# A change to a kernel

A Trainium2 kernel in Tile for eight cores. Each change is traced through the code before it is run; then its result is given, and at the end why.

## The inputs

From the reference program:

~~~python
kernel_name = 'mk_hybrid_d1_jaxref_r8_80ab53'
~~~

The reference program's inputs, by name, type and shape, before any split over the cores:

~~~text
L0_attn_a_x: bfloat16 [2, 1024, 128]
L0_attn_a_Wq: bfloat16 [128, 128]
L0_attn_a_Wk: bfloat16 [128, 128]
L0_attn_a_Wv: bfloat16 [128, 128]
L0_attn_a_Wo: bfloat16 [128, 128]
L0_attn_b_W_in: bfloat16 [128, 136]
L0_attn_b_b_in: bfloat16 [136]
L0_attn_b_W_g: bfloat16 [136, 8]
L0_attn_b_b_g: bfloat16 [8]
L0_attn_b_W_out: bfloat16 [136, 128]
L0_attn_b_b_out: bfloat16 [128]
L0_ffn_gate_w: bfloat16 [16, 128]
L0_ffn_gate_bias: bfloat16 [16]
L0_ffn_gate_proj: bfloat16 [16, 176, 128]
L0_ffn_up_proj: bfloat16 [16, 176, 128]
L0_ffn_down_proj: bfloat16 [16, 128, 176]
L0_ffn_shared_gate_w: bfloat16 [352, 128]
L0_ffn_shared_up_w: bfloat16 [352, 128]
L0_ffn_shared_down_w: bfloat16 [128, 352]
~~~

## The kernel

This version passes the check below. Parts that the changes do not touch are left out, as marked.

~~~python
import numpy as np
import ml_dtypes
import concourse.bass as bass
from concourse import mybir
from concourse.libnrt import get_dma_mask_from_physical, logical_to_physical_core_id
F32 = mybir.dt.float32
F16 = mybir.dt.float16
BF16 = mybir.dt.bfloat16
ALU = mybir.AluOpType
ACTF = mybir.ActivationFunctionType
NCH = 22
NC2 = 11
NSH = 4
PSH = 88
UEV = (2, 4, 6)
CWP = (1, 2, 4, 5)
STREAM_LAG = 2
def input_shard_spec():
    return {"L0_attn_a_x": ("core_a", None, None)}
def _rope_tab(tok):
    fr = 1.0 / 10000.0 ** (np.arange(0, 8, 2, dtype=np.float64) / 8)
    ang = np.asarray(tok, np.float64)[..., None] * fr
    c, s = np.cos(ang), np.sin(ang)
    tab = np.zeros(ang.shape[:-1] + (16,))
    tab[..., 0:8:2] = c
    tab[..., 1:8:2] = c
    tab[..., 8:16:2] = -s
    tab[..., 9:16:2] = s
    return tab.astype(np.float32)
def _consts():
    p = np.arange(128)
    kv = _rope_tab(p[:, None] * 8 + np.arange(8)[None, :]).reshape(128, 128)
    own = np.zeros((8, 128, 40), np.float32)
    for r in range(8):
        q = r % 4
        own[r, :, 0:16] = _rope_tab(q * 128 + p)
        own[r, :, 16:32] = _rope_tab(512 + q * 128 + p)
        own[r, :, 32 + r] = 1.0
    ident = np.eye(128)
    cen = np.eye(128) - 1.0 / 128
    head = p // 8
# ... lines 42 to 47 left out
def kernel(tc, ins, outs):
# ... lines 49 to 54 left out
    with (
# ... lines 56 to 58 left out
        tc.sbuf_pool(name="wk", bufs=2) as wk,
        tc.psum_pool(name="pw", bufs=4) as pw,
        tc.psum_pool(name="pm", bufs=2) as pm,
        tc.psum_pool(name="py", bufs=2) as py,
    ):
        V, S, G, T = nc.vector, nc.scalar, nc.gpsimd, nc.tensor
        def ps_w(shape, dt=F32):
            return pw.tile(shape, dt, name="w", tag="w")
        def ps_m(shape, dt=F32):
            return pm.tile(shape, dt, name="m", tag="m")
        def ps_y(shape, dt=F32):
            return py.tile(shape, dt, name="y", tag="y")
        out_s = sb.tile([128, 8, 2, 128], BF16, name="out_s")
        ex_a = sb.tile([8, 8, 2], F32, name="ex_a")
        ex_b = sb.tile([8, 8, 2], F32, name="ex_b")
        S.preload_act_table_set("sqrt_and_others")
        pid = nc.sync.partition_id()
        r4 = pid % 4
        def load(q, shape, src, nm, dt=BF16):
            t = sb.tile(shape, dt, name=nm)
            q.dma_start(out=t[:], in_=src)
            return t
        w3 = sb.tile([128, 3, 128], BF16, name="w3")
# ... lines 82 to 86 left out
        sg_n = load(nc.scalar, [PSH, NSH, 128], ins["L0_ffn_shared_gate_w"].rearrange("(p c) h -> p c h", c=NSH), "sg_n")
        su_n = load(nc.scalar, [PSH, NSH, 128], ins["L0_ffn_shared_up_w"].rearrange("(p c) h -> p c h", c=NSH), "su_n")
        xo = load(nc.sync, [128, 2, 128], x[0].rearrange("(s t) h -> t s h", s=2)[bass.ds(r4 * 128, 128)], "xo")
        own = load(nc.sync, [128, 40], own_d[bass.ds(pid * 128, 128), :], "own", F32)
        wo = load(nc.gpsimd, [128, 128], ins["L0_attn_a_Wo"][:, :], "wo")
        gw = load(nc.gpsimd, [16, 128], ins["L0_ffn_gate_w"][:, :], "gw")
        gbias = load(nc.gpsimd, [128, 16], ins["L0_ffn_gate_bias"][:].partition_broadcast(128), "gbias")
        gt_n = sb.tile([128, 2, NC2, 128], BF16, name="gt_n")
        up_n = sb.tile([128, 2, NC2, 128], BF16, name="up_n")
        dn_n = sb.tile([128, 2, 8, 176], BF16, name="dn_n")
# ... lines 97 to 106 left out
        win = load(nc.gpsimd, [128, 136], ins["L0_attn_b_W_in"][:, :], "win")
        wg = load(nc.gpsimd, [128, 8], ins["L0_attn_b_W_g"][0:128, :], "wg")
        wg8 = load(nc.gpsimd, [8, 8], ins["L0_attn_b_W_g"][128:136, :], "wg8")
        wout = load(nc.gpsimd, [128, 128], ins["L0_attn_b_W_out"][0:128, :], "wout")
        wout8 = load(nc.gpsimd, [8, 128], ins["L0_attn_b_W_out"][128:136, :], "wout8")
        bin_c = load(nc.gpsimd, [128, 1], ins["L0_attn_b_b_in"][0:128].unsqueeze(1), "bin_c")
        bin8 = load(nc.gpsimd, [8, 1], ins["L0_attn_b_b_in"][128:136].unsqueeze(1), "bin8")
        bg8 = load(nc.gpsimd, [8, 1], ins["L0_attn_b_b_g"][:].unsqueeze(1), "bg8")
        bout = load(nc.gpsimd, [1, 128], ins["L0_attn_b_b_out"][:].unsqueeze(0), "bout")
        cb = pack[:, 0:208].bitcast(BF16)
        tkv = pack[:, 208:336].rearrange("p (n c) -> p n c", n=8)
        ident = cb[:, 0:128]
        cen = cb[:, 128:256]
        m128 = cb[:, 256:384]
        m16 = cb[:, 384:400]
        tb = cb[:, 400:416]
        G.memset(out_s[:], 0.0)
        V.memset(ex_a[:], 0.0)
        V.memset(ex_b[:], 0.0)
        ET = mybir.EngineType
        with (
            tc.collective(
                replica_groups=[list(range(8))], sems=4, shared_outs=[out_s[:], ex_a[:], ex_b[:]]
            ) as cc,
            tc.manual_schedule(engines={ET.PE, ET.DVE, ET.Activation, ET.Pool}),
        ):
            mhalf = sb.tile([128, 1], F32, name="mhalf")
            V.memset(mhalf[:], -0.5)
            eps5 = sb.tile([128, 1], F32, name="eps5")
            V.memset(eps5[:], 1e-5)
            ones1 = sb.tile([1, 128], F16, name="ones1")
            V.memset(ones1[:], 1.0)
            zer = sb.tile([8, 128], F32, name="zer")
            V.memset(zer[:], 0.0)
            s5 = [sb.tile([8, 2, 5], F32, name="s5a"), sb.tile([8, 2, 5], F32, name="s5b")]
            V.memset(s5[0][:], 0.0)
            g8 = [sb.tile([128, 2, 8], F32, name=f"g8_{i}") for i in range(3)]
            for t in g8:
                V.memset(t[:], -1e30)
            vo = sb.tile([128, 8, 129], F16, name="vo")
            V.memset(vo[:, :, 128:129], 1.0)
            xT = sb.tile([128, 8, 128], BF16, name="xT")
# ... lines 149 to 151 left out
            ident16 = sb.tile([128, 128], F16, name="ident16")
            S.copy(out=ident16[:], in_=ident)
            ident32 = sb.tile([128, 128], F32, name="ident32")
# ... lines 155 to 159 left out
            wkv = sb.tile([128, 3, 128], F16, name="wkv")
            wq = sb.tile([128, 2, 128], F16, name="wq")
            S.copy(out=wkv[:, 1, 0::2], in_=pwc[:, 1, 1::2])
            S.copy(out=wkv[:, 1, 1::2], in_=pwc[:, 1, 0::2])
            def stats(src, n, nm):
                st = sb.tile([128, n, 6], F32, name="st" + nm)
                for i in range(n):
                    V.bn_stats(out=st[:, i, :], in_=src[:, i, :])
                d = sb.tile([128, n], F32, name="d" + nm)
                V.tensor_tensor(d[:], st[:, :, 1], st[:, :, 4], ALU.subtract)
                V.scalar_tensor_tensor(out=d[:], in0=d[:], scalar=0.25, in1=d[:], op0=ALU.mult, op1=ALU.mult)
                m = sb.tile([128, n], F32, name="m2" + nm)
                V.tensor_tensor(m[:], st[:, :, 2], st[:, :, 5], ALU.add)
                V.scalar_tensor_tensor(out=d[:], in0=m[:], scalar=1.0 / 128, in1=d[:], op0=ALU.mult, op1=ALU.add)
                rs = sb.tile([128, n], F32, name="rs" + nm)
# ... lines 175 to 180 left out
            tkr = sb.tile([128, 8, 16], F32, name="tkr")
            V.tensor_tensor(tkr[:], tkv, rskv[:].unsqueeze(2).to_broadcast([128, 8, 16]), ALU.mult)
            gT = sb.tile([128, NCH + NSH, 128], BF16, name="gT")
            uT = sb.tile([128, NCH + NSH, 128], BF16, name="uT")
            dT = sb.tile([128, NCH + NSH, 128], BF16, name="dT")
            def evac(dst, src, e):
                if e is S:
                    S.copy(out=dst, in_=src)
                else:
                    V.tensor_copy(out=dst, in_=src)
            def tr_block(dst, src, a, c0, c1, e):
                pt = ps_w([128, 8, 128], BF16)
                for c in range(c0, c1):
                    T.transpose(pt[:, c - c0, :], src[:, c, :], ident)
                evac(dst[:, a * NC2 + c0 : a * NC2 + c1, :], pt[:, 0 : c1 - c0, :], e)
            k16 = sb.tile([128, 8, 128], F16, name="k16")
            vk = ps_y([128, 129])
            def kv_mm(n):
                pk = ps_w([128, 3, 128])
                T.matmul(pk[:].rearrange("p a b -> p (a b)"), lhsT=xT[:, n, :], rhs=wkv[:].rearrange("p a b -> p (a b)"), start=True, stop=True)
                return pk
            t12 = [sb.tile([128, 4, 2, 128], F16, name=f"t12_{h}") for h in range(2)]
            ks = [sb.tile([128, 4, 128], F16, name=f"ks_{h}") for h in range(2)]
            def kv_ev(n, pk):
                V.tensor_tensor(
                    t12[n // 4][:, n % 4, :, :].rearrange("p a (h e) -> p a h e", e=8),
                    pk[:, 0:2, :].rearrange("p a (h e) -> p a h e", e=8),
                    tkr[:, n, :].rearrange("p (a e) -> p a e", a=2).unsqueeze(2).to_broadcast([128, 2, 16, 8]),
                    ALU.mult,
                )
                S.activation(vo[:, n, 0:128], pk[:, 2, :], ACTF.Copy, scale=rskv[:, n : n + 1])
            xoT = sb.tile([128, 2, 128], BF16, name="xoT")
# ... lines 213 to 226 left out
            for n in range(4):
                T.matmul(vk[:], lhsT=k16[:, n, :], rhs=vo[:, n, :], start=(n == 0), stop=False)
# ... lines 229 to 231 left out
            for n in range(4, 8):
                T.matmul(vk[:], lhsT=k16[:, n, :], rhs=vo[:, n, :], start=False, stop=(n == 7))
            V.reciprocal(rso[:], rso[:])
            tor = sb.tile([128, 2, 16], F32, name="tor")
# ... lines 236 to 239 left out
            q12 = sb.tile([128, 2, 2, 128], F16, name="q12")
# ... lines 241 to 250 left out
            qs = sb.tile([128, 2, 128], F16, name="qs")
            V.tensor_tensor(qs[:], q12[:, :, 0, :], q12[:, :, 1, :], ALU.add)
            V.tensor_scalar(qs[:], qs[:], 0.0, None, ALU.max)
            m16s = sb.tile([128, 144], F16, name="m16s")
# ... lines 255 to 266 left out
            qT = sb.tile([128, 2, 128], F16, name="qT")
# ... lines 268 to 272 left out
            den = sb.tile([128, 2, 16], F32, name="den")
            V.tensor_scalar(den[:], pn[:, :, 128:144], 1e-6 / 1024, None, ALU.add)
            V.reciprocal(den[:], den[:])
            at = sb.tile([128, 2, 128], F16, name="at")
# ... lines 277 to 285 left out
            atT = sb.tile([128, 2, 128], F16, name="atT")
# ... lines 287 to 291 left out
            x1 = sb.tile([128, 2, 128], F32, name="x1")
            V.tensor_tensor(x1[:], pa[:], xo[:], ALU.add)
            gwT = sb.tile([128, 16], F32, name="gwT")
            b2 = sb.tile([128, 16], F32, name="b2")
            def gate_weights():
                pg = ps_m([128, 16], BF16)
                T.transpose(pg[:], gw[:], ident[0:16, 0:16])
                V.tensor_copy(out=gwT[:], in_=pg[:])
                V.tensor_scalar(b2[:], gbias[:], 0.5, None, ALU.add)
            wfold = sb.tile([128, 136], F16, name="wfold")
            hb = sb.tile([8, 1], F32, name="hb")
            bs32 = sb.tile([8, 1], F32, name="bs32")
            bo = sb.tile([1, 128], F16, name="bo")
            def fold_recur():
                pwi = ps_m([128, 136], BF16)
                T.transpose(pwi[:, 0:128], win[:, 0:128], ident)
                winT = sb.tile([128, 128], BF16, name="winT")
                S.copy(out=winT[:], in_=pwi[:, 0:128])
                yield
                pwi8 = ps_m([8, 128], BF16)
                T.transpose(pwi8[:], win[:, 128:136], ident)
                winT8 = sb.tile([8, 128], BF16, name="winT8")
                S.copy(out=winT8[:], in_=pwi8[:])
                yield
                pf = ps_m([128, 128 + 8])
                T.matmul(pf[:, 0:128], lhsT=winT[:], rhs=wout[:], start=True, stop=True)
                T.matmul(pf[:, 128:136], lhsT=winT[:], rhs=wg[:], start=True, stop=False)
                T.matmul(pf[:, 128:136], lhsT=winT8[:], rhs=wg8[:], start=False, stop=True)
                S.copy(out=wfold[:], in_=pf[:])
                yield
                pb = ps_m([8, 136])
                T.matmul(pb[0:8, 0:1], lhsT=wg[:], rhs=bin_c[:], start=True, stop=False)
                T.matmul(pb[0:8, 0:1], lhsT=wg8[:], rhs=bin8[:], start=False, stop=True)
                T.matmul(pb[0:1, 8:136], lhsT=bin_c[:], rhs=wout[:], start=True, stop=True)
                yield
                V.tensor_tensor(hb[:], pb[0:8, 0:1], bg8[:], ALU.add)
                V.tensor_tensor(bo[:], pb[0:1, 8:136], bout[:], ALU.add)
                G.tensor_scalar(hb[:], hb[:], 0.5, None, ALU.mult)
                G.tensor_copy(out=bs32[:], in_=bin8[:])
                yield
            def layernorm(src, dst, n):
                st = wk.tile([128, 2, 6], F32, name="lst", tag="lst")
                mv = wk.tile([128, 2, 2], F32, name="lmv", tag="lmv")
                ve = wk.tile([128, 2], F32, name="lve", tag="lve")
                for i in range(n):
                    V.bn_stats(out=st[:, i, :], in_=src[:, i, :])
                for i in range(n):
                    V.bn_aggr(out=mv[:, i, :], in_=st[:, i, :])
                V.tensor_scalar(ve[:, 0:n], mv[:, 0:n, 1], 1e-5, None, ALU.add)
                G.tensor_tensor(ve[:, 0:n], ve[:, 0:n], mhalf[:].to_broadcast([128, n]), ALU.pow)
                yield
                for i in range(n):
                    V.tensor_scalar(dst[:, i, :], src[:, i, :], mv[:, i, 0:1], ve[:, i : i + 1], ALU.subtract, ALU.mult)
                yield
            def prep(xin, n, gi, H):
                g8t = g8[gi]
                xn = wk.tile([128, 2, 128], F32, name="xn", tag="xn")
                yield from layernorm(xin, xn, n)
                pt = ps_m([128, n, 128])
                for i in range(n):
                    T.transpose(pt[:, i, :], xn[:, i, :], ident32[:])
                xh = wk.tile([128, n, 128], F16, name="xh", tag=f"xh{n}")
                S.copy(out=xh[:], in_=pt[:])
                xf = wk.tile([128, n, 128], F32, name="xf", tag=f"xf{n}")
                V.tensor_copy(out=xf[:], in_=pt[:])
                for i in range(n):
                    H[i]["xh"] = xh[:, i, :]
                yield
                pl = ps_m([128, n, 16])
                for i in range(n):
                    T.matmul(pl[:, i, :], lhsT=xf[:, i, :], rhs=gwT[:], start=True, stop=True)
                t = wk.tile([128, 2, 16], F32, name="t", tag="t")
                S.activation(t[:, 0:n, :], pl[:], ACTF.Tanh, scale=0.5)
                yield
                sf = wk.tile([128, 2, 16], F32, name="sf", tag="sf")
                V.scalar_tensor_tensor(out=sf[:, 0:n, :], in0=t[:, 0:n, :], scalar=0.5, in1=b2[:].unsqueeze(1).to_broadcast([128, n, 16]), op0=ALU.mult, op1=ALU.add)
                s1 = wk.tile([128, 2, 16], F32, name="s1", tag="s1")
                G.tensor_scalar(s1[:, 0:n, :], t[:, 0:n, :], 1.0, None, ALU.add)
                prs = sf[:, 0:n, :].rearrange("p s (g b) -> p (s g) b", b=2)
                hi = wk.tile([128, 2, 4, 2], F32, name="hi", tag="hi")
                hif = hi[:, 0:n].rearrange("p s g a -> p (s g a)")
                V.tensor_tensor(hif, prs[:, :, 0], prs[:, :, 1], ALU.max)
                pp = wk.tile([128, 2, 4, 2], F32, name="pp", tag="pp")
                ppf = pp[:, 0:n].rearrange("p s g a -> p (s g a)")
                V.tensor_tensor(ppf, prs[:, :, 0], prs[:, :, 1], ALU.add)
                pmx = wk.tile([128, 2, 4], F32, name="pmx", tag="pmx")
                V.tensor_tensor(pmx[:, 0:n], pp[:, 0:n, :, 0], pp[:, 0:n, :, 1], ALU.max)
                hs = wk.tile([128, 2, 4], F32, name="hs", tag="hs")
# ... lines 380 to 382 left out
                v8 = wk.tile([128, 2, 8], F32, name="v8", tag="v8")
                for i in range(n):
                    V.max(out=v8[:, i, :], in_=g8t[:, i, :])
                tm = wk.tile([128, 2, 16], F32, name="tm", tag="tm")
# ... lines 387 to 395 left out
                v8b = wk.tile([128, 2, 8], F32, name="v8b", tag="v8b")
                for i in range(n):
                    V.max(out=v8b[:, i, :], in_=tm[:, i, :])
                sm = wk.tile([128, 2], F32, name="sm", tag="sm")
# ... lines 400 to 406 left out
                cwx = wk.tile([128, 2, 16, 16], F16, name="cwx", tag="cwx")
# ... lines 408 to 414 left out
                cwb = wk.tile([128, n, 2, 128], F16, name="cwb", tag=f"cwb{n}")
# ... lines 416 to 419 left out
            GROUPS = [(NCH, NCH + NSH, PSH)]
            GROUPS += [(a * NC2 + c, a * NC2 + min(c + 4, NC2), 128) for a in range(2) for c in range(0, NC2, 4)]
            def head(h, gi):
# ... lines 423 to 431 left out
                sg = wk.tile([128, 4, 128], F16, name="sg", tag="sg", bufs=4)
                S.activation(sg[0:P, 0:n, :], pg[0:P, 0:n, :], ACTF.Silu)
                ac = wk.tile([128, 4, 128], F16, name="ac", tag="ac", bufs=10)
                if gi in UEV:
                    u16 = wk.tile([128, 4, 128], F16, name="u16", tag="u16", bufs=3)
# ... lines 437 to 441 left out
            def weight(h, gi, ac):
                if gi == 0:
                    return
                c0, c1, P = GROUPS[gi]
                E = G if gi in CWP else V
                cwa = h["cwb"][:, c0 // NC2, :]
                E.tensor_tensor(ac[:, 0 : c1 - c0, :], ac[:, 0 : c1 - c0, :], cwa.unsqueeze(1).to_broadcast([128, c1 - c0, 128]), ALU.mult)
            def tail(h, gi, ac):
                c0, c1, P = GROUPS[gi]
                if gi == 0:
                    h["y"] = ps_y([128, 128])
                for c in range(c0, c1):
                    T.matmul(
                        h["y"][:], lhsT=ac[0:P, c - c0, :], rhs=dT[0:P, c, :],
                        start=(gi == 0 and c == c0), stop=(gi == len(GROUPS) - 1 and c == c1 - 1),
                    )
            sides = []
            def advance(k=1):
                for _ in range(k):
                    for g in list(sides):
                        try:
                            next(g)
                        except StopIteration:
                            sides.remove(g)
            def run_ffn(H, done, k, extra=None):
                todo = [(h, gi) for h in range(len(H)) for gi in range(len(GROUPS))]
                wait_w, wait_t = [], []
                step = 0
                while todo or wait_w or wait_t:
                    if extra:
                        extra(step)
                    ready_t = [e for e in wait_t if e[0] <= step]
                    if todo:
                        h, gi = todo[0]
                        while "xh" not in H[h]:
                            advance()
                        todo.pop(0)
                        ac = head(H[h], gi)
                        wait_w.append((h, gi, ac))
                    if not todo:
                        while wait_w and "cwb" not in H[wait_w[0][0]]:
                            advance()
                    keep = 1 if todo else 0
                    m = 0
                    while len(wait_w) > keep and m < 3 and (wait_w[0][1] == 0 or "cwb" in H[wait_w[0][0]]):
                        h, gi, ac = wait_w.pop(0)
                        weight(H[h], gi, ac)
                        wait_t.append((step + 1, h, gi, ac))
                        m += 1
                    for e in ready_t:
                        wait_t.remove(e)
                        _, h, gi, ac = e
                        tail(H[h], gi, ac)
                        if gi == len(GROUPS) - 1:
                            done(h)
                    advance(k)
                    step += 1
            LP = [None, None]
            x1p = [None, None]
            x2 = [None, None]
            def recur(y, i):
                xin = sb.tile([128, 1, 128], F32, name=f"x1p_{i}")
                x1p[i] = xin
                V.tensor_tensor(xin[:, 0, :], y[:], x1[:, i, :], ALU.add)
                xn = wk.tile([128, 1, 128], F16, name="xnb", tag="xnb")
                yield from layernorm(xin, xn, 1)
                pt = ps_m([128, 128], F16)
                T.transpose(pt[:], xn[:, 0, :], ident16[:])
                xnT = wk.tile([128, 128], F16, name="xnT", tag="xnT")
                S.copy(out=xnT[:], in_=pt[:])
                yield
                pz = ps_m([8, 2, 128])
                T.matmul(pz[:, 0, :], lhsT=wfold[:, 128:136], rhs=xnT[:], start=True, stop=True)
                T.matmul(pz[:, 1, :], lhsT=win[:, 128:136], rhs=xnT[:], start=True, stop=True)
                tg = wk.tile([8, 128], F32, name="tg", tag="tg")
                S.activation(tg[:], pz[:, 0, :], ACTF.Tanh, bias=hb[:], scale=0.5)
                yield
                g = wk.tile([8, 128], F32, name="g", tag="g")
                V.tensor_scalar(g[:], tg[:], 0.5, 0.5, ALU.mult, ALU.add)
                og = wk.tile([8, 128], F32, name="og", tag="og")
                V.tensor_scalar(og[:], tg[:], -0.5, 0.5, ALU.mult, ALU.add)
                V.scalar_tensor_tensor(out=og[:], in0=pz[:, 1, :], scalar=bs32[:], in1=og[:], op0=ALU.add, op1=ALU.mult)
                lp = wk.tile([8, 128, 2], F32, name="lp", tag="lp")
                V.tensor_tensor_scan(out=lp[:, :, 0], data0=g[:], data1=zer[:], initial=1.0, op0=ALU.mult, op1=ALU.add)
                V.tensor_tensor_scan(out=lp[:, :, 1], data0=g[:], data1=og[:], initial=0.0, op0=ALU.mult, op1=ALU.add)
                LP[i] = lp
                yield
                ex = (ex_a, ex_b)[i]
                inc = cc.remote_dma_broadcast_einops(ex[:], lp[:, 127, :], remote_sem=cc.sems[i], repeat="R p f -> S p R f")
                cc.wait_inc(cc.sems[i], inc, acquire=[ex[:]])
                for _ in range(EXW[i]):
                    yield
                s = s5[i]
                if i == 1:
                    G.tensor_copy(out=s[:, :, 0], in_=s5[0][:, :, 4])
                for b in range(2):
                    V.tensor_tensor_scan(
                        out=s[:, b, 1:5], data0=ex[:, 4 * b : 4 * b + 4, 0], data1=ex[:, 4 * b : 4 * b + 4, 1],
                        initial=0.0 if i == 0 else s[:, b, 0:1], op0=ALU.mult, op1=ALU.add,
                    )
                si = wk.tile([8, 1], F32, name="si", tag="si")
                jk = wk.tile([8, 2, 4], F32, name="jk", tag="jk")
                V.scalar_tensor_tensor(
                    out=jk[:], in0=s[:, :, 0:4], scalar=1.0,
                    in1=own[0:8, 32:40].rearrange("p (a b) -> p a b", a=2),
                    op0=ALU.mult, op1=ALU.mult, accum_out=si[:],
                )
                stt = wk.tile([8, 128], F16, name="stt", tag="stt")
                V.scalar_tensor_tensor(out=stt[:], in0=lp[:, :, 0], scalar=si[:], in1=lp[:, :, 1], op0=ALU.mult, op1=ALU.add)
                po = ps_m([128, 128])
                T.matmul(po[:], lhsT=xnT[:], rhs=wfold[:, 0:128], start=True, stop=False)
                T.matmul(po[:], lhsT=ones1[:], rhs=bo[:], start=False, stop=False)
                T.matmul(po[:], lhsT=stt[:], rhs=wout8[:], start=False, stop=True)
                yield
                t = sb.tile([128, 1, 128], F32, name=f"x2_{i}")
                V.tensor_tensor(t[:, 0, :], po[:], xin[:, 0, :], ALU.add)
                x2[i] = t
                yield from prep(t, 1, 1 + i, [H2[i]])
            o16 = [None, None]
            def send(i):
                for arm in tc.SwitchCoreId([mybir.EngineType.Pool]):
                    rank = arm.logical % 8
                    base = arm.logical - rank
                    phys = logical_to_physical_core_id(base, arm.node_id_4)
                    mask = get_dma_mask_from_physical(int(arm) % 128, phys)
                    cc.remote_dma(
                        out_s[:, rank, i, :], o16[i][:], remote_sem=cc.sems[2 + i],
                        pid=phys % 8, routing_id=arm.pa.rid, dma_engine_mask=mask,
                    )
                    if rank == 0:
                        tot = 0
                        for rr in range(8):
                            p2 = logical_to_physical_core_id(base + rr, arm.node_id_4)
                            tot += bin(get_dma_mask_from_physical(p2, phys)).count("1")
                        cc.wait_inc(cc.sems[2 + i], tot, acquire=[out_s[:, :, i, :]])
                for b in range(2):
                    (nc.sync if b == 0 else nc.scalar).dma_start(
                        out=out[b, i * 512 : (i + 1) * 512, :].rearrange("(r p) h -> p r h", p=128),
                        in_=out_s[:, 4 * b : 4 * b + 4, i, :],
                    )
            H1 = [{}, {}]
            H2 = [{}, {}]
            EXW = (4, 4)
            P1 = prep(x1, 2, 0, H1)
            next(P1)
            gate_weights()
            tr_block(uT, up_n[:, 0], 0, 6, NC2, S)
# ... lines 589 to 591 left out
            def more_weights(step):
# ... lines 593 to 608 left out
                if step == 7:
                    tr_block(dT, dnv[1], 1, 6, NC2, V)
                    sides.append(fold_recur())
            def done1(h):
                sides.append(recur(H1[h]["y"], h))
            def done2(h):
                o16[h] = sb.tile([128, 128], BF16, name=f"o16_{h}")
                V.tensor_tensor(o16[h][:], H2[h]["y"][:], x2[h][:, 0, :], ALU.add)
                send(h)
            run_ffn(H1, done1, 2, more_weights)
            run_ffn(H2, done2, 2)
~~~

## The check

Each version is built for the chip and then run in the instruction-level simulator with its race detector on. The run must end, and the outputs must be finite and agree with the reference within bounds. A version can fail by a data race, a semaphore race, a deadlock, NaN or inf, wrong values, a read of memory that it has not written, or a refusal by the build. The simulator fills memory that was never written with NaN and refuses most reads of bytes that still belong to an earlier tile. Tile gives a tile its slot at its first write; tiles of one tag take their slots in the order in which the code first writes them, while other ready work may be reordered; a deadlock over slots is found when the kernel is built. The race detector takes semaphore waits and drains, with what follows from them, as order. Queue order serves between TensorE's matmuls and transposes, except in the row-tile case below; on another engine it does not order a compute instruction's write after an earlier compute instruction's read, whatever the distance. It also counts as data races, when nothing orders them, two engines on one PSUM bank and 32-partition quadrant, reads included; two matmuls from different row tiles of one tiling mode into one bank and quadrant; and two Pool instructions in which different Q7 cores both read or both write the same 16 partitions, the cores being counted from each operand's start partition. A wait on an engine's compute instruction covers its earlier compute instructions. Most reads of SBUF or PSUM bytes last written under another tensor's name are refused, padding included.

## Change 1, to the kernel above

~~~diff
--- before.py
+++ after.py
@@ -33,8 +33,8 @@
     own = np.zeros((8, 128, 40), np.float32)
     for r in range(8):
         q = r % 4
-        own[r, :, 0:16] = _rope_tab(q * 128 + p)
-        own[r, :, 16:32] = _rope_tab(512 + q * 128 + p)
+        own[r, :, 0:16] = _rope_tab(q * 256 + p)
+        own[r, :, 16:32] = _rope_tab(q * 256 + 128 + p)
         own[r, :, 32 + r] = 1.0
     ident = np.eye(128)
     cen = np.eye(128) - 1.0 / 128
@@ -59,7 +59,8 @@
         tc.sbuf_pool(name="wk", bufs=2) as wk,
         tc.psum_pool(name="pw", bufs=4) as pw,
         tc.psum_pool(name="pm", bufs=2) as pm,
-        tc.psum_pool(name="py", bufs=2) as py,
+        tc.psum_pool(name="py", bufs=1) as py,
+        tc.psum_pool(name="pd", bufs=1) as pd,
     ):
         V, S, G, T = nc.vector, nc.scalar, nc.gpsimd, nc.tensor
         def ps_w(shape, dt=F32):
@@ -69,8 +70,7 @@
         def ps_y(shape, dt=F32):
             return py.tile(shape, dt, name="y", tag="y")
         out_s = sb.tile([128, 8, 2, 128], BF16, name="out_s")
-        ex_a = sb.tile([8, 8, 2], F32, name="ex_a")
-        ex_b = sb.tile([8, 8, 2], F32, name="ex_b")
+        ex = sb.tile([8, 8, 2], F32, name="ex")
         S.preload_act_table_set("sqrt_and_others")
         pid = nc.sync.partition_id()
         r4 = pid % 4
@@ -86,7 +86,7 @@
         nc.sync.dma_start(out=w3[:, 0, :], in_=ins["L0_attn_a_Wq"][:, :])
         sg_n = load(nc.scalar, [PSH, NSH, 128], ins["L0_ffn_shared_gate_w"].rearrange("(p c) h -> p c h", c=NSH), "sg_n")
         su_n = load(nc.scalar, [PSH, NSH, 128], ins["L0_ffn_shared_up_w"].rearrange("(p c) h -> p c h", c=NSH), "su_n")
-        xo = load(nc.sync, [128, 2, 128], x[0].rearrange("(s t) h -> t s h", s=2)[bass.ds(r4 * 128, 128)], "xo")
+        xo = load(nc.sync, [128, 2, 128], x[0, bass.ds(r4 * 256, 256), :].rearrange("(s t) h -> t s h", s=2), "xo")
         own = load(nc.sync, [128, 40], own_d[bass.ds(pid * 128, 128), :], "own", F32)
         wo = load(nc.gpsimd, [128, 128], ins["L0_attn_a_Wo"][:, :], "wo")
         gw = load(nc.gpsimd, [16, 128], ins["L0_ffn_gate_w"][:, :], "gw")
@@ -111,8 +111,10 @@
         wout8 = load(nc.gpsimd, [8, 128], ins["L0_attn_b_W_out"][128:136, :], "wout8")
         bin_c = load(nc.gpsimd, [128, 1], ins["L0_attn_b_b_in"][0:128].unsqueeze(1), "bin_c")
         bin8 = load(nc.gpsimd, [8, 1], ins["L0_attn_b_b_in"][128:136].unsqueeze(1), "bin8")
-        bg8 = load(nc.gpsimd, [8, 1], ins["L0_attn_b_b_g"][:].unsqueeze(1), "bg8")
-        bout = load(nc.gpsimd, [1, 128], ins["L0_attn_b_b_out"][:].unsqueeze(0), "bout")
+        bro = sb.tile([128, 144], BF16, name="bro")
+        nc.gpsimd.dma_start(out=bro[:, 0:128], in_=ins["L0_attn_b_b_out"][:].partition_broadcast(128))
+        nc.gpsimd.dma_start(out=bro[:, 128:136], in_=ins["L0_attn_b_b_g"][:].partition_broadcast(128))
+        nc.gpsimd.dma_start(out=bro[:, 136:144], in_=ins["L0_attn_b_b_in"][128:136].partition_broadcast(128))
         cb = pack[:, 0:208].bitcast(BF16)
         tkv = pack[:, 208:336].rearrange("p (n c) -> p n c", n=8)
         ident = cb[:, 0:128]
@@ -121,12 +123,11 @@
         m16 = cb[:, 384:400]
         tb = cb[:, 400:416]
         G.memset(out_s[:], 0.0)
-        V.memset(ex_a[:], 0.0)
-        V.memset(ex_b[:], 0.0)
+        V.memset(ex[:], 0.0)
         ET = mybir.EngineType
         with (
             tc.collective(
-                replica_groups=[list(range(8))], sems=4, shared_outs=[out_s[:], ex_a[:], ex_b[:]]
+                replica_groups=[list(range(8))], sems=3, shared_outs=[out_s[:], ex[:]]
             ) as cc,
             tc.manual_schedule(engines={ET.PE, ET.DVE, ET.Activation, ET.Pool}),
         ):
@@ -134,13 +135,18 @@
             V.memset(mhalf[:], -0.5)
             eps5 = sb.tile([128, 1], F32, name="eps5")
             V.memset(eps5[:], 1e-5)
-            ones1 = sb.tile([1, 128], F16, name="ones1")
-            V.memset(ones1[:], 1.0)
             zer = sb.tile([8, 128], F32, name="zer")
             V.memset(zer[:], 0.0)
-            s5 = [sb.tile([8, 2, 5], F32, name="s5a"), sb.tile([8, 2, 5], F32, name="s5b")]
-            V.memset(s5[0][:], 0.0)
-            g8 = [sb.tile([128, 2, 8], F32, name=f"g8_{i}") for i in range(3)]
+            s5 = sb.tile([8, 2, 5], F32, name="s5")
+            V.memset(s5[:], 0.0)
+            wz = sb.tile([128, 512], BF16, name="wz")
+            V.memset(wz[:], 0.0)
+            pdt = pd.tile([128, 512], F32, name="pdt")
+            def warm(k):
+                for _ in range(k):
+                    T.matmul(pdt[:], lhsT=wz[:, 0:128], rhs=wz[:], start=True, stop=True)
+            warm(8)
+            g8 = [sb.tile([128, 2, 8], F32, name=f"g8_{i}") for i in range(2)]
             for t in g8:
                 V.memset(t[:], -1e30)
             vo = sb.tile([128, 8, 129], F16, name="vo")
@@ -194,7 +200,7 @@
                     T.transpose(pt[:, c - c0, :], src[:, c, :], ident)
                 evac(dst[:, a * NC2 + c0 : a * NC2 + c1, :], pt[:, 0 : c1 - c0, :], e)
             k16 = sb.tile([128, 8, 128], F16, name="k16")
-            vk = ps_y([128, 129])
+            vk = ps_y([128, 2, 256])[:, 0, 0:129]
             def kv_mm(n):
                 pk = ps_w([128, 3, 128])
                 T.matmul(pk[:].rearrange("p a b -> p (a b)"), lhsT=xT[:, n, :], rhs=wkv[:].rearrange("p a b -> p (a b)"), start=True, stop=True)
@@ -225,12 +231,12 @@
             for n in range(4, 8):
                 kv_ev(n, kv_mm(n))
             for n in range(4):
-                T.matmul(vk[:], lhsT=k16[:, n, :], rhs=vo[:, n, :], start=(n == 0), stop=False)
+                T.matmul(vk, lhsT=k16[:, n, :], rhs=vo[:, n, :], start=(n == 0), stop=False)
             S.preload_act_table_set("silu_and_others")
             V.tensor_tensor(ks[1][:], t12[1][:, :, 0, :], t12[1][:, :, 1, :], ALU.add)
             V.tensor_scalar(k16[:, 4:8, :], ks[1][:], 0.0, None, ALU.max)
             for n in range(4, 8):
-                T.matmul(vk[:], lhsT=k16[:, n, :], rhs=vo[:, n, :], start=False, stop=(n == 7))
+                T.matmul(vk, lhsT=k16[:, n, :], rhs=vo[:, n, :], start=False, stop=(n == 7))
             V.reciprocal(rso[:], rso[:])
             tor = sb.tile([128, 2, 16], F32, name="tor")
             V.tensor_tensor(
@@ -296,72 +302,81 @@
             def gate_weights():
                 pg = ps_m([128, 16], BF16)
                 T.transpose(pg[:], gw[:], ident[0:16, 0:16])
-                V.tensor_copy(out=gwT[:], in_=pg[:])
-                V.tensor_scalar(b2[:], gbias[:], 0.5, None, ALU.add)
-            wfold = sb.tile([128, 136], F16, name="wfold")
-            hb = sb.tile([8, 1], F32, name="hb")
-            bs32 = sb.tile([8, 1], F32, name="bs32")
-            bo = sb.tile([1, 128], F16, name="bo")
+                gwt = sb.tile([128, 16], BF16, name="gwt")
+                S.copy(out=gwt[:], in_=pg[:])
+                pg = ps_m([128, 16])
+                T.matmul(pg[:], lhsT=cen, rhs=gwt[:], start=True, stop=True)
+                S.copy(out=gwT[:], in_=pg[:])
+                G.tensor_scalar(b2[:], gbias[:], 0.5, None, ALU.add)
+            wfold = sb.tile([128, 144], F16, name="wfold")
+            brow = sb.tile([128, 144], F32, name="brow")
             def fold_recur():
-                pwi = ps_m([128, 136], BF16)
-                T.transpose(pwi[:, 0:128], win[:, 0:128], ident)
-                winT = sb.tile([128, 128], BF16, name="winT")
-                S.copy(out=winT[:], in_=pwi[:, 0:128])
-                yield
-                pwi8 = ps_m([8, 128], BF16)
-                T.transpose(pwi8[:], win[:, 128:136], ident)
-                winT8 = sb.tile([8, 128], BF16, name="winT8")
-                S.copy(out=winT8[:], in_=pwi8[:])
-                yield
-                pf = ps_m([128, 128 + 8])
+                pwi = ps_m([128, 2, 128])
+                T.matmul(pwi[:, 0, :], lhsT=win[:, 0:128], rhs=cen, start=True, stop=True)
+                T.matmul(pwi[0:8, 1, :], lhsT=win[:, 128:136], rhs=cen, start=True, stop=True)
+                winT = sb.tile([128, 128], F16, name="winT")
+                S.copy(out=winT[:], in_=pwi[:, 0, :])
+                winT8 = sb.tile([8, 128], F16, name="winT8")
+                S.copy(out=winT8[:], in_=pwi[0:8, 1, :])
+                binx = sb.tile([128, 128], BF16, name="binx")
+                G.tensor_copy(out=binx[:], in_=bin_c[:].to_broadcast([128, 128]))
+                binx8 = sb.tile([8, 128], BF16, name="binx8")
+                G.tensor_copy(out=binx8[:], in_=bin8[:].to_broadcast([8, 128]))
+                yield
+                pf = ps_m([128, 144])
                 T.matmul(pf[:, 0:128], lhsT=winT[:], rhs=wout[:], start=True, stop=True)
                 T.matmul(pf[:, 128:136], lhsT=winT[:], rhs=wg[:], start=True, stop=False)
                 T.matmul(pf[:, 128:136], lhsT=winT8[:], rhs=wg8[:], start=False, stop=True)
+                T.matmul(pf[:, 136:144], lhsT=cen, rhs=win[:, 128:136], start=True, stop=True)
                 S.copy(out=wfold[:], in_=pf[:])
                 yield
-                pb = ps_m([8, 136])
-                T.matmul(pb[0:8, 0:1], lhsT=wg[:], rhs=bin_c[:], start=True, stop=False)
-                T.matmul(pb[0:8, 0:1], lhsT=wg8[:], rhs=bin8[:], start=False, stop=True)
-                T.matmul(pb[0:1, 8:136], lhsT=bin_c[:], rhs=wout[:], start=True, stop=True)
-                yield
-                V.tensor_tensor(hb[:], pb[0:8, 0:1], bg8[:], ALU.add)
-                V.tensor_tensor(bo[:], pb[0:1, 8:136], bout[:], ALU.add)
-                G.tensor_scalar(hb[:], hb[:], 0.5, None, ALU.mult)
-                G.tensor_copy(out=bs32[:], in_=bin8[:])
-                yield
-            def layernorm(src, dst, n):
-                st = wk.tile([128, 2, 6], F32, name="lst", tag="lst")
+                pb = ps_m([128, 136])
+                T.matmul(pb[:, 0:128], lhsT=binx[:], rhs=wout[:], start=True, stop=True)
+                T.matmul(pb[:, 128:136], lhsT=binx[:], rhs=wg[:], start=True, stop=False)
+                T.matmul(pb[:, 128:136], lhsT=binx8[:], rhs=wg8[:], start=False, stop=True)
+                V.tensor_tensor(brow[:, 0:136], pb[:], bro[:, 0:136], ALU.add)
+                G.tensor_copy(out=brow[:, 136:144], in_=bro[:, 136:144])
+                yield
+            def rstd(src, i, mv, rs):
+                st = wk.tile([128, 6], F32, name="lst", tag="lst", bufs=4)
+                V.bn_stats(out=st[:], in_=src)
+                V.bn_aggr(out=mv[:, i, :], in_=st[:])
+            def prep(xin, H, gi, nw):
+                n = 2
+                g8t = g8[gi]
                 mv = wk.tile([128, 2, 2], F32, name="lmv", tag="lmv")
                 ve = wk.tile([128, 2], F32, name="lve", tag="lve")
                 for i in range(n):
-                    V.bn_stats(out=st[:, i, :], in_=src[:, i, :])
-                for i in range(n):
-                    V.bn_aggr(out=mv[:, i, :], in_=st[:, i, :])
-                V.tensor_scalar(ve[:, 0:n], mv[:, 0:n, 1], 1e-5, None, ALU.add)
-                G.tensor_tensor(ve[:, 0:n], ve[:, 0:n], mhalf[:].to_broadcast([128, n]), ALU.pow)
-                yield
-                for i in range(n):
-                    V.tensor_scalar(dst[:, i, :], src[:, i, :], mv[:, i, 0:1], ve[:, i : i + 1], ALU.subtract, ALU.mult)
-                yield
-            def prep(xin, n, gi, H):
-                g8t = g8[gi]
-                xn = wk.tile([128, 2, 128], F32, name="xn", tag="xn")
-                yield from layernorm(xin, xn, n)
+                    rstd(xin[:, i, :], i, mv, ve)
+                V.tensor_scalar(ve[:], mv[:, :, 1], 1e-5, None, ALU.add)
+                G.tensor_tensor(ve[:], ve[:], mhalf[:].to_broadcast([128, n]), ALU.pow)
                 pt = ps_m([128, n, 128])
                 for i in range(n):
-                    T.transpose(pt[:, i, :], xn[:, i, :], ident32[:])
-                xh = wk.tile([128, n, 128], F16, name="xh", tag=f"xh{n}")
-                S.copy(out=xh[:], in_=pt[:])
-                xf = wk.tile([128, n, 128], F32, name="xf", tag=f"xf{n}")
-                V.tensor_copy(out=xf[:], in_=pt[:])
-                for i in range(n):
+                    T.transpose(pt[:, i, :], xin[:, i, :], ident32[:])
+                xf = wk.tile([128, n, 128], F32, name="xf", tag="xf")
+                S.copy(out=xf[:], in_=pt[:])
+                warm(nw)
+                yield
+                pl = ps_m([128, n, 16])
+                for i in range(n):
+                    T.matmul(pl[:, i, :], lhsT=xf[:, i, :], rhs=gwT[:], start=True, stop=True)
+                warm(nw)
+                xn = wk.tile([128, 2, 128], F16, name="xn", tag="xn")
+                for i in range(n):
+                    V.tensor_scalar(xn[:, i, :], xin[:, i, :], mv[:, i, 0:1], ve[:, i : i + 1], ALU.subtract, ALU.mult)
+                hr = wk.tile([128, 2], F32, name="hr", tag="hr")
+                V.tensor_scalar(hr[:], ve[:], 0.5, None, ALU.mult)
+                pt = ps_m([128, n, 128], F16)
+                for i in range(n):
+                    T.transpose(pt[:, i, :], xn[:, i, :], ident16[:])
+                xh = wk.tile([128, n, 128], F16, name="xh", tag="xh")
+                for i in range(n):
+                    S.copy(out=xh[:, i, :], in_=pt[:, i, :])
                     H[i]["xh"] = xh[:, i, :]
                 yield
-                pl = ps_m([128, n, 16])
-                for i in range(n):
-                    T.matmul(pl[:, i, :], lhsT=xf[:, i, :], rhs=gwT[:], start=True, stop=True)
                 t = wk.tile([128, 2, 16], F32, name="t", tag="t")
-                S.activation(t[:, 0:n, :], pl[:], ACTF.Tanh, scale=0.5)
+                for i in range(n):
+                    S.activation(t[:, i, :], pl[:, i, :], ACTF.Tanh, scale=hr[:, i : i + 1])
                 yield
                 sf = wk.tile([128, 2, 16], F32, name="sf", tag="sf")
                 V.scalar_tensor_tensor(out=sf[:, 0:n, :], in0=t[:, 0:n, :], scalar=0.5, in1=b2[:].unsqueeze(1).to_broadcast([128, n, 16]), op0=ALU.mult, op1=ALU.add)
@@ -446,13 +461,14 @@
                 E = G if gi in CWP else V
                 cwa = h["cwb"][:, c0 // NC2, :]
                 E.tensor_tensor(ac[:, 0 : c1 - c0, :], ac[:, 0 : c1 - c0, :], cwa.unsqueeze(1).to_broadcast([128, c1 - c0, 128]), ALU.mult)
+            ybank = {}
             def tail(h, gi, ac):
                 c0, c1, P = GROUPS[gi]
                 if gi == 0:
-                    h["y"] = ps_y([128, 128])
+                    h["y"] = ybank["y"][:, h["i"], 0:128]
                 for c in range(c0, c1):
                     T.matmul(
-                        h["y"][:], lhsT=ac[0:P, c - c0, :], rhs=dT[0:P, c, :],
+                        h["y"], lhsT=ac[0:P, c - c0, :], rhs=dT[0:P, c, :],
                         start=(gi == 0 and c == c0), stop=(gi == len(GROUPS) - 1 and c == c1 - 1),
                     )
             sides = []
@@ -496,67 +512,78 @@
                             done(h)
                     advance(k)
                     step += 1
-            LP = [None, None]
-            x1p = [None, None]
-            x2 = [None, None]
-            def recur(y, i):
-                xin = sb.tile([128, 1, 128], F32, name=f"x1p_{i}")
-                x1p[i] = xin
-                V.tensor_tensor(xin[:, 0, :], y[:], x1[:, i, :], ALU.add)
-                xn = wk.tile([128, 1, 128], F16, name="xnb", tag="xnb")
-                yield from layernorm(xin, xn, 1)
-                pt = ps_m([128, 128], F16)
-                T.transpose(pt[:], xn[:, 0, :], ident16[:])
-                xnT = wk.tile([128, 128], F16, name="xnT", tag="xnT")
-                S.copy(out=xnT[:], in_=pt[:])
-                yield
-                pz = ps_m([8, 2, 128])
-                T.matmul(pz[:, 0, :], lhsT=wfold[:, 128:136], rhs=xnT[:], start=True, stop=True)
-                T.matmul(pz[:, 1, :], lhsT=win[:, 128:136], rhs=xnT[:], start=True, stop=True)
-                tg = wk.tile([8, 128], F32, name="tg", tag="tg")
-                S.activation(tg[:], pz[:, 0, :], ACTF.Tanh, bias=hb[:], scale=0.5)
-                yield
+            x1p = sb.tile([128, 2, 128], F32, name="x1p")
+            x2b = sb.tile([128, 2, 128], F32, name="x2b")
+            x2 = sb.tile([128, 2, 128], F32, name="x2")
+            lp = sb.tile([8, 256, 2], F32, name="lp")
+            def recur(y, i, nw):
+                V.tensor_tensor(x1p[:, i, :], y, x1[:, i, :], ALU.add)
+                mv = wk.tile([128, 1, 2], F32, name="rmv", tag="rmv")
+                ve = wk.tile([128, 1], F32, name="rve", tag="rve")
+                rstd(x1p[:, i, :], 0, mv, ve)
+                V.tensor_scalar(ve[:], mv[:, :, 1], 1e-5, None, ALU.add)
+                G.tensor_tensor(ve[:], ve[:], mhalf[:], ALU.pow)
+                xb_ = wk.tile([128, 128], F32, name="xpb", tag="xpb")
+                G.tensor_tensor(xb_[:], x1p[:, i, :], brow[:, 0:128], ALU.add)
+                pt = ps_m([128, 128])
+                T.transpose(pt[:], x1p[:, i, :], ident32[:])
+                xr = wk.tile([128, 128], F16, name="xr", tag="xr")
+                S.copy(out=xr[:], in_=pt[:])
+                warm(nw)
+                yield
+                pz = ps_m([128, 144])
+                T.matmul(pz[:], lhsT=xr[:], rhs=wfold[:], start=True, stop=True)
+                warm(nw)
+                z = wk.tile([128, 16], F32, name="z", tag="z")
+                V.scalar_tensor_tensor(out=z[:], in0=pz[:, 128:144], scalar=ve[:], in1=brow[:, 128:144], op0=ALU.mult, op1=ALU.add)
+                yield
+                tg = wk.tile([128, 8], F32, name="tg", tag="tg")
+                S.activation(tg[:], z[:, 0:8], ACTF.Tanh, scale=0.5)
+                V.scalar_tensor_tensor(out=x2b[:, i, :], in0=pz[:, 0:128], scalar=ve[:], in1=xb_[:], op0=ALU.mult, op1=ALU.add)
+                yield
+                gb = wk.tile([128, 2, 8], F32, name="gb", tag="gb")
+                V.tensor_scalar(gb[:, 0, :], tg[:], 0.5, 0.5, ALU.mult, ALU.add)
+                V.tensor_scalar(gb[:, 1, :], tg[:], -0.5, 0.5, ALU.mult, ALU.add)
+                V.tensor_tensor(gb[:, 1, :], gb[:, 1, :], z[:, 8:16], ALU.mult)
+                pt = ps_m([8, 2, 128])
+                for j in range(2):
+                    T.transpose(pt[:, j, :], gb[:, j, :], ident32[:])
+                warm(nw)
                 g = wk.tile([8, 128], F32, name="g", tag="g")
-                V.tensor_scalar(g[:], tg[:], 0.5, 0.5, ALU.mult, ALU.add)
-                og = wk.tile([8, 128], F32, name="og", tag="og")
-                V.tensor_scalar(og[:], tg[:], -0.5, 0.5, ALU.mult, ALU.add)
-                V.scalar_tensor_tensor(out=og[:], in0=pz[:, 1, :], scalar=bs32[:], in1=og[:], op0=ALU.add, op1=ALU.mult)
-                lp = wk.tile([8, 128, 2], F32, name="lp", tag="lp")
-                V.tensor_tensor_scan(out=lp[:, :, 0], data0=g[:], data1=zer[:], initial=1.0, op0=ALU.mult, op1=ALU.add)
-                V.tensor_tensor_scan(out=lp[:, :, 1], data0=g[:], data1=og[:], initial=0.0, op0=ALU.mult, op1=ALU.add)
-                LP[i] = lp
-                yield
-                ex = (ex_a, ex_b)[i]
-                inc = cc.remote_dma_broadcast_einops(ex[:], lp[:, 127, :], remote_sem=cc.sems[i], repeat="R p f -> S p R f")
-                cc.wait_inc(cc.sems[i], inc, acquire=[ex[:]])
-                for _ in range(EXW[i]):
-                    yield
-                s = s5[i]
-                if i == 1:
-                    G.tensor_copy(out=s[:, :, 0], in_=s5[0][:, :, 4])
+                S.copy(out=g[:], in_=pt[:, 0, :])
+                yield
+                t0 = 128 * i
+                V.tensor_tensor_scan(
+                    out=lp[:, t0 : t0 + 128, 0], data0=g[:], data1=zer[:],
+                    initial=1.0 if i == 0 else lp[:, 127, 0:1], op0=ALU.mult, op1=ALU.add,
+                )
+                V.tensor_tensor_scan(
+                    out=lp[:, t0 : t0 + 128, 1], data0=g[:], data1=pt[:, 1, :],
+                    initial=0.0 if i == 0 else lp[:, 127, 1:2], op0=ALU.mult, op1=ALU.add,
+                )
+                yield
+            def exchange():
+                inc = cc.remote_dma_broadcast_einops(ex[:], lp[:, 255, :], remote_sem=cc.sems[0], repeat="R p f -> S p R f")
+                cc.wait_inc(cc.sems[0], inc, acquire=[ex[:]])
                 for b in range(2):
                     V.tensor_tensor_scan(
-                        out=s[:, b, 1:5], data0=ex[:, 4 * b : 4 * b + 4, 0], data1=ex[:, 4 * b : 4 * b + 4, 1],
-                        initial=0.0 if i == 0 else s[:, b, 0:1], op0=ALU.mult, op1=ALU.add,
+                        out=s5[:, b, 1:5], data0=ex[:, 4 * b : 4 * b + 4, 0], data1=ex[:, 4 * b : 4 * b + 4, 1],
+                        initial=0.0, op0=ALU.mult, op1=ALU.add,
                     )
                 si = wk.tile([8, 1], F32, name="si", tag="si")
                 jk = wk.tile([8, 2, 4], F32, name="jk", tag="jk")
                 V.scalar_tensor_tensor(
-                    out=jk[:], in0=s[:, :, 0:4], scalar=1.0,
+                    out=jk[:], in0=s5[:, :, 0:4], scalar=1.0,
                     in1=own[0:8, 32:40].rearrange("p (a b) -> p a b", a=2),
                     op0=ALU.mult, op1=ALU.mult, accum_out=si[:],
                 )
-                stt = wk.tile([8, 128], F16, name="stt", tag="stt")
+                stt = wk.tile([8, 256], F16, name="stt", tag="stt")
                 V.scalar_tensor_tensor(out=stt[:], in0=lp[:, :, 0], scalar=si[:], in1=lp[:, :, 1], op0=ALU.mult, op1=ALU.add)
-                po = ps_m([128, 128])
-                T.matmul(po[:], lhsT=xnT[:], rhs=wfold[:, 0:128], start=True, stop=False)
-                T.matmul(po[:], lhsT=ones1[:], rhs=bo[:], start=False, stop=False)
-                T.matmul(po[:], lhsT=stt[:], rhs=wout8[:], start=False, stop=True)
-                yield
-                t = sb.tile([128, 1, 128], F32, name=f"x2_{i}")
-                V.tensor_tensor(t[:, 0, :], po[:], xin[:, 0, :], ALU.add)
-                x2[i] = t
-                yield from prep(t, 1, 1 + i, [H2[i]])
+                pst = ps_m([128, 2, 128])
+                warm(4)
+                for i in range(2):
+                    T.matmul(pst[:, i, :], lhsT=stt[:, 128 * i : 128 * i + 128], rhs=wout8[:], start=True, stop=True)
+                V.tensor_tensor(x2[:], pst[:], x2b[:], ALU.add)
             o16 = [None, None]
             def send(i):
                 for arm in tc.SwitchCoreId([mybir.EngineType.Pool]):
@@ -565,7 +592,7 @@
                     phys = logical_to_physical_core_id(base, arm.node_id_4)
                     mask = get_dma_mask_from_physical(int(arm) % 128, phys)
                     cc.remote_dma(
-                        out_s[:, rank, i, :], o16[i][:], remote_sem=cc.sems[2 + i],
+                        out_s[:, rank, i, :], o16[i][:], remote_sem=cc.sems[1 + i],
                         pid=phys % 8, routing_id=arm.pa.rid, dma_engine_mask=mask,
                     )
                     if rank == 0:
@@ -573,18 +600,18 @@
                         for rr in range(8):
                             p2 = logical_to_physical_core_id(base + rr, arm.node_id_4)
                             tot += bin(get_dma_mask_from_physical(p2, phys)).count("1")
-                        cc.wait_inc(cc.sems[2 + i], tot, acquire=[out_s[:, :, i, :]])
+                        cc.wait_inc(cc.sems[1 + i], tot, acquire=[out_s[:, :, i, :]])
                 for b in range(2):
                     (nc.sync if b == 0 else nc.scalar).dma_start(
-                        out=out[b, i * 512 : (i + 1) * 512, :].rearrange("(r p) h -> p r h", p=128),
+                        out=out[b].rearrange("(r s p) h -> s p r h", s=2, p=128)[i],
                         in_=out_s[:, 4 * b : 4 * b + 4, i, :],
                     )
-            H1 = [{}, {}]
-            H2 = [{}, {}]
-            EXW = (4, 4)
-            P1 = prep(x1, 2, 0, H1)
+            F = fold_recur()
+            H1 = [{"i": 0}, {"i": 1}]
+            H2 = [{"i": 0}, {"i": 1}]
+            gate_weights()
+            P1 = prep(x1, H1, 0, 0)
             next(P1)
-            gate_weights()
             tr_block(uT, up_n[:, 0], 0, 6, NC2, S)
             sides.append(P1)
             sdv = sd_n[:].rearrange("h (p c) -> h c p", c=NSH)
@@ -608,12 +635,25 @@
                     tr_block(dT, dnv[1], 1, 0, 6, S)
                 if step == 7:
                     tr_block(dT, dnv[1], 1, 6, NC2, V)
-                    sides.append(fold_recur())
+                    sides.append(F)
             def done1(h):
-                sides.append(recur(H1[h]["y"], h))
+                for _ in F:
+                    pass
+                R = recur(H1[h]["y"], h, 2 * h)
+                if h == 0:
+                    sides.append(R)
+                else:
+                    for _ in R:
+                        pass
             def done2(h):
                 o16[h] = sb.tile([128, 128], BF16, name=f"o16_{h}")
-                V.tensor_tensor(o16[h][:], H2[h]["y"][:], x2[h][:, 0, :], ALU.add)
+                V.tensor_tensor(o16[h][:], H2[h]["y"], x2[:, h, :], ALU.add)
                 send(h)
-            run_ffn(H1, done1, 2, more_weights)
-            run_ffn(H2, done2, 2)
+            ybank["y"] = ps_y([128, 2, 256])
+            run_ffn(H1, done1, 1, more_weights)
+            advance(20)
+            exchange()
+            P2 = prep(x2, H2, 1, 2)
+            sides.append(P2)
+            ybank["y"] = ps_y([128, 2, 256])
+            run_ffn(H2, done2, 1)
~~~

### Trace

1. The hunks in order.
   - `_consts`: rope rows for tokens `q*256+p` and `q*256+128+p`.
   - Pools: `py` drops to 1 buffer; new `pd` with 1.
   - `ex_a`, `ex_b` become one `ex`.
   - `xo` loads 256 contiguous tokens.
   - `bg8`, `bout` become `bro` [128,144].
   - `sems=3`; one `s5`; `wz`, `pdt`, `warm`; two `g8`.
   - `vk` becomes a slice of a whole-bank tile.
   - `gate_weights`, `fold_recur` use `cen`; new `wfold`, `brow`; `layernorm` becomes `rstd`; `prep` is rewritten.
   - `tail` writes `ybank["y"][:, h["i"], 0:128]`.
   - `recur` becomes token-major, with a separate `exchange`.
   - `send` uses `cc.sems[1 + i]` and a new `out` view.
   - The driver uses k=1, drains `F`, and runs the second `recur` inline.

2. Token layout. `xo[t,s]` holds token `r4*256 + s*128 + t`. `own[:, 0:16]` and `own[:, 16:32]` carry the rope of s=0 and s=1. The output view `"(r s p) h -> s p r h"` with `[i]` gives row `r*256 + i*128 + p`, filled from `out_s[:, 4b+r, i, :]`. All three agree. The x rearrange now follows the dynamic slice; it only splits 256 into 2×128.

3. PSUM space: 4 + 2 + 1 + 1 = 8 banks. `[128, 2, 256]` F32 is 2048 bytes, `pdt` 2048 bytes, `pwi` 1024, `pf` 576. One bank each; the total is exactly eight.

4. Can the two y groups in one bank destroy each other? The Trainium skill's PSUM page says a `first_mm` clears written bits over the whole 2 KiB bank for the quadrants touched. Group h=0 takes columns 0..127, h=1 columns 256..383. `wait_w` and `wait_t` are FIFO, so the last tail of h=0 is issued before `start=True` of h=1, and matmuls complete in program order. Only bits clear, so h=0's sums remain. The V read of `y` in `recur` and the PE writes of h=1 share the bank of one tile, where Tile serialises different engines by bank. Closed.

5. Does `py` with one buffer lock up? `vk`'s reads precede the tails. The first `ybank` tile is read last by the inline `recur` of h=1, before the second `ybank` is written. `h["y"]` is already an AP, and its uses dropped `[:]`. Any other use of `ps_y` lies in unseen lines.

6. Slots of tag m (two). Gate: pg→0, pg→1. `prep`: pt→0, pl→1, second pt→0 after the `xf` copy. `pl` is read by tanh one segment later. Does anything take slot 1 in between? At step 0 the segment runs inside `while "xh" not in H[h]`; head follows, then `advance`, which issues tanh. `P1` is the only side until step 7, though head's body is unseen. In `recur`, pt→A, pz→B, gate pt→A; `pz` is read by `z` and `x2b` before another tile needs B. In fold, pwi, pf and pb are each consumed in their own segment. No cycle appears.

7. Must `recur` 0 have scanned before `recur` 1 reads `lp[:, 127, 0:1]`? Heads take steps 0..6 for h=0 and 7..13 for h=1. The last h=0 weight comes at step 7, its tail and `done1(0)` at step 8. The h=1 last weight is at step 13, the tail at 14. R gets advances at steps 8..13, and its scans are in the fifth segment, step 12. If cwb arrives late, say after step 6, weights of h=0 go 3 at step 7 and 3 at step 8, done is at step 9, and the fifth advance is step 13. That still precedes step 14. The `ac` ring in that late case holds at most nine, under `bufs=10`. How many yields the unseen part of prep has is not shown.

8. `F` is drained in `done1(0)`, so `wfold` and `brow` are complete first. Its exhausted generator then raises StopIteration in `advance` and is removed. `done1` is called from `run_ffn`, not from within a generator.

9. Algebra of the gate. `cen` is symmetric, and 127/128 and −1/128 are exact in bf16. `gwT = cen·gw`, so `pl = x·cen·gw`; tanh with scale `hr = 0.5·rstd` equals the old tanh of half the normalised logit. Matmul and transpose stay fp32, so the top-k choice keeps its precision.

10. Algebra of the fold. `pwi[:,0,:] = win^T·cen`, so `pf[:,0:128] = cen·win·wout`. Columns 128:136 add the `winT8·wg8` term, 136:144 are `cen·win8`; all 144 are written before the copy. Starts inside `pf` come only after earlier groups have stopped. `binx^T·wout` repeats the bias row on 128 partitions. `brow` gets 0:136 from V and 136:144 from Pool. `z = pz·rstd + bias` and `tanh(0.5·z)` match the old half-scaled bias; `x2b` adds x1p, the bias row and the projection. Mixed F16 and BF16 operands already occur in the passing `win`×`xnT`.

11. Scans. The first uses SBUF `g` and `zer`; the second has only `pt[:, 1, :]` in PSUM, so the one-PSUM-input rule holds. Does ACT's read of `pt[:, 0, :]` meet V's read of the same bank? The first scan needs `g`, so V waits for the ACT copy before the second scan. The gate transposes read `gb`, written wholly by V. The carried initials come from `lp[:, 127]` on the same 8 partitions, with a Tile semaphore.

12. Exchange. `lp[:, 255, :]` is [8,2], the old shape, sent once into `ex` [8,8,2], which is memset before the collective and read after `acquire=[ex[:]]`. The four chunk states scan from 0 into `s5[:, b, 1:5]`; `s5[:, :, 0]` is the memset zero. Times the one-hot this gives the state at the core's 256-token chunk. `advance(20)` leaves no side running first. Semaphore indices are 0, 1, 2 of three, each with one wait.

13. Warm matmuls write `pdt` from the memset `wz`, K=128, PE only, never read. Overwrites are in PE order. No unwritten bytes enter.

14. dT order: `more_weights` keeps its steps, and k=1 can only delay tails, so no tail overtakes its transposed block. `g8[1]` is full width and memset; `prep(x2, H2, 1, 2)` uses index 1. `ones1`, `bo`, `hb` have no printed use left.

15. Weighing. No fault was met. The riskiest new access is `initial=lp[:, 127, 0:1]`, closed by the inline `for _ in R` at h=1 coming after R's fifth advance. The shared y bank is next, closed by FIFO tails. Residual doubt rests on unseen lines of prep and of the attention part. The forecast is a pass.

Verdict before the run: it passes the check (chance of passing: 80 in 100).

### Result

The version passed the check.

## Why change 1 passed

A near version read memory that it had not written, or went out of bounds:

~~~text
concourse.bass_interp.WorkerFailure: Worker process crashed during simulation: 1 (exit code 1), 2 (exit code 1), 3 (exit code 1), 4 (exit code 1), 5 (exit code 1), 6 (exit code 1), 7 (exit code 1), 8 (exit code 1)
Worker 1 raised RuntimeError: Attempt to read data for sbuf tensor brow_392 (id: 73) accessed memory that's uninitialized
(The other workers' errors are in this exception's `raised`, and on stderr.)
~~~

From that version to this one:

~~~diff
--- before.py
+++ after.py
@@ -607,4 +607,5 @@
                         in_=out_s[:, 4 * b : 4 * b + 4, i, :],
                     )
+            F = fold_recur()
             H1 = [{"i": 0}, {"i": 1}]
             H2 = [{"i": 0}, {"i": 1}]
@@ -635,6 +636,8 @@
                 if step == 7:
                     tr_block(dT, dnv[1], 1, 6, NC2, V)
-                    sides.append(fold_recur())
+                    sides.append(F)
             def done1(h):
+                for _ in F:
+                    pass
                 R = recur(H1[h]["y"], h, 2 * h)
                 if h == 0:
~~~

The order between `fold_recur` and `recur` could most easily have broken. `fold_recur` enters `sides` at step 7 and needs three advances; `brow` is written only in the third. With k=1 the first comes at the end of step 7.

Group 6 of h=0 has its head at step 6, its weight at 7 and its tail at 8 (if `cwb` is not late), so `done1(0)` runs at step 8. Without the drain, that step's advance takes the fold only through its second segment, `S.copy(out=wfold[:], in_=pf[:])`. It then starts `recur`, whose first segment issues `G.tensor_tensor(xb_[:], x1p[:, i, :], brow[:, 0:128], ALU.add)`. The write of `brow` would follow at step 9.

The near version's message names `brow` as uninitialized; it does not name the instruction, which is likely this add.

Here `F = fold_recur()` gives the generator a name, and `for _ in F: pass` in `done1` issues the rest before `recur` is built. The read then follows the write in the traced code, and Tile adds the wait. The rule, that in straight code Tile makes a read wait for a write only if the write is traced earlier, comes from the code and the message together.

On a chip. No chip run of this version is shown, and a pass in the simulator leaves that open.

The trace in hindsight. The forecast was right. Step 8 decided it: "`F` is drained in `done1(0)`, so `wfold` and `brow` are complete first." It does not count how far the fold would otherwise have got, namely two of three segments at step 8. Step 7 supplies that step number.

Recounted: `done1(0)` at step 8, or 9 if `cwb` comes after step 6; scans in the fifth advance, at 12 or 13; the last tail at 14; eight PSUM banks.

Steps 5, 6 and 7 rest partly on left-out lines: the reads of `vk`, `head`, `more_weights` and the yields of `prep`. The pass settles, for the simulator, the doubts about PSUM slots and the shared y bank.

To carry over. When generators advanced a step at a time have their advance rate lowered or their segments changed, count at which step each producer's last segment is issued against the first read in its consumer, and look for a line that drains the producer first.
